# Rescheduling the split fp32 product pipeline: tile saves, bank release semaphore, mean/bias double buffering, and the final residual adds

A Trainium2 kernel in raw Bass, reviewed for correctness before it was run.

## The reference

~~~python
import numpy as np
import jax
import jax.numpy as jnp
def _softmax(x, axis=-1):
    return jax.nn.softmax(x, axis=axis)
def _gelu(x):
    return jax.nn.gelu(x, approximate=True)
def _silu(x):
    return jax.nn.silu(x)
def _sigmoid(x):
    return jax.nn.sigmoid(x)
def _layernorm(x, axis=-1, eps=1e-05):
    m = jnp.mean(x, axis=axis, keepdims=True)
    v = jnp.var(x, axis=axis, keepdims=True)
    return (x - m) / jnp.sqrt(v + eps)
def _scatter_add(tgt, idx, src, axis=0):
    return tgt.at[idx].add(src)
def _segment_sum(src, seg, n):
    return jax.ops.segment_sum(src, seg, n)
kernel_name = 'mk_cond_resid_d1_seqx_r2_4806c4'
def setup_inputs(seed: int=0):
    np.random.seed(seed)
    _w = jnp.asarray
    def _rec_inputs():
        import jax
        import jax.numpy as jnp
        _rk = jax.random.key(seed)
        x = 0.000341 + 1 * jax.random.normal(jax.random.fold_in(_rk, 1), (4, 1024, 512), jnp.float32)
        _lenS = 1024 - jax.random.randint(jax.random.fold_in(_rk, 7), (4,), 0, max(1, 1024 // 4) + 1, jnp.int32)
        _lenS2 = 1024 - jax.random.randint(jax.random.fold_in(_rk, 8), (4,), 0, max(1, 1024 // 4) + 1, jnp.int32)
        cond_512 = -0.003599 + 1.01223 * jax.random.normal(jax.random.fold_in(_rk, 11), (4, 256), jnp.float32)
        return (x, cond_512)
    x, cond_512 = _rec_inputs()
    def _L0_cond_setup():
        import jax, jax.numpy as jnp
        import numpy as np
        B, L, D = (8, 1024, 512)
        key = jax.random.key(seed)
        k0, k1, k2, k3 = jax.random.split(key, 4)
        hidden0 = jax.random.normal(k0, (B, D // 2), dtype=jnp.float32)
        hidden1 = jax.random.normal(k1, (B, D // 2), dtype=jnp.float32)
        x = jax.random.normal(k2, (B, L, D), dtype=jnp.float32)
        W = jax.random.normal(k3, (3 * D, D), dtype=jnp.float32) * (1.0 / np.sqrt(3 * D))
        b = jnp.zeros((D,), dtype=jnp.float32)
        return {'hidden0': hidden0, 'hidden1': hidden1, 'x': x, 'W': W, 'b': b}
    _L0_cond_all = _L0_cond_setup()
    _L0_cond_in = {k: v for k, v in _L0_cond_all.items() if k in ('W', 'b')}
    del _L0_cond_all
    return {'x': x, 'cond_512': cond_512, 'L0_cond_W': _L0_cond_in['W'], 'L0_cond_b': _L0_cond_in['b']}
def reference(x, cond_512, L0_cond_W, L0_cond_b):
    import jax
    import jax.numpy as jnp
    def _L0_cond_ref(hidden0, hidden1, x, W, b):
        import jax, jax.numpy as jnp
        import numpy as np
        B, L, D = (8, 1024, 512)
        hidden = jnp.concatenate([hidden0, hidden1], axis=-1)
        x_mean = jnp.mean(x, axis=1, keepdims=True)
        ones_L = jnp.ones((1, L, 1), dtype=x.dtype)
        fused = jnp.concatenate([x, x_mean * ones_L, hidden[:, None, :] * ones_L], axis=-1)
        relation = jax.nn.relu(jnp.einsum('bld,do->blo', fused, W) + b)
        return relation
    x = x + _L0_cond_ref(cond_512, cond_512, x, L0_cond_W, L0_cond_b)
    return x
_drawn_inputs = setup_inputs
def setup_inputs(seed=0):
    import zlib
    import numpy as np
    out = dict(_drawn_inputs(seed))
    spreads = {'L0_cond_b': (0.0, 0.1)}
    factors = {}
    for name, (base, spread) in spreads.items():
        noise = np.random.default_rng([zlib.crc32(name.encode()), seed]).standard_normal(out[name].shape)
        drawn = base * np.exp(spread * noise) if base else spread * noise
        out[name] = jnp.asarray(drawn.astype(out[name].dtype))
    for name, factor in factors.items():
        out[name] = (out[name] * factor).astype(out[name].dtype)
    return out
~~~

## The kernel before

This version passed the check below.

~~~python
from contextlib import ExitStack
import concourse.bass as bass
from concourse import mybir
F32 = mybir.dt.float32
F32R = mybir.dt.float32r
BF16 = mybir.dt.bfloat16
ALU = mybir.AluOpType
ACT = mybir.ActivationFunctionType
P = 128
Q = 32
NQ = P // Q
ORDER = (0, 2, 1, 3)
LOW, HIGH = (0, 1), (2, 3)
NL = 512
HL = NL // 2
LB = NL // Q
XT_BANKS = 2
Y_BANKS = 4
SLOTS = 4
RELU_RING = 8
BACK_RING = 4
WARM = 14
def build(nc, x, cond, w, bvec, out):
    B, L, D = x.shape
    C = cond.shape[1]
    NK = D // P
    H = L // NL
    G = B * H
    CK = C // P
    LAST = G - 1
    assert D == NK * P and D == NQ * NK * Q and H == 2 and w.shape == (3 * D, D) and 2 * C == D
    assert B == 4 and NK % XT_BANKS == 0 and NK == Y_BANKS == BACK_RING and RELU_RING == H * NK
    pieces = [(0, l, HL, k) for l in (0, HL) for k in range(NK)]
    pieces += [(g, 0, NL, k) for g in range(1, G) for k in range(NK)]
    def pieces_to(g):
        return NK * g + NK * (g > 0 if isinstance(g, int) else 1)
    tiles = [(g, t) for g in range(LAST) for t in range(NK)]
    SAVED = H * NK
    def steps_of_x(n, ahead):
        return 1 if SLOTS <= n // NK + ahead < G else 0
    xv = x.rearrange("b (h lb lm) (j e) -> (b h) j lm lb e", h=H, lm=Q, j=NQ)
    ov = out.rearrange("b (h lb lm) (j e) -> (b h) j lm lb e", h=H, lm=Q, j=NQ)
    NR = NL // P
    x_rows = x.rearrange("b (h r p) o -> (b h) p r o", h=H, p=P)
    out_rows = out.rearrange("b (h r p) o -> (b h) p r o", h=H, p=P)
    wv = w[0:2 * D, :].rearrange("(s j k m) o -> s j m k o", s=2, j=NQ, m=Q)
    w3v = w[2 * D:3 * D, :].rearrange("(r p k) o -> r p k o", r=2, k=CK)
    cv = cond.rearrange("b (j e) -> j b e", j=NQ)
    bias_line = nc.dram_tensor("bias_line", [D], F32).ap()
    def by_tile(rows):
        return rows.rearrange("p (j t m) -> p t j m", j=NQ, t=NK)
    def as_tiles(rows):
        return rows.rearrange("p t (j m) -> p t j m", j=NQ)
    with ExitStack() as ctx:
        def sb(name, shape, dt=F32):
            return ctx.enter_context(nc.sbuf_tensor(name, shape, dt))
        def psum(name, shape):
            return ctx.enter_context(nc.psum_tensor(name, shape, F32))
        def sem(name):
            return ctx.enter_context(nc.semaphore(name))
        xa = sb("xa", [P, G, LB, P])
        w1 = sb("w1", [P, NK, D])
        w2 = sb("w2", [P, NK, D])
        w3 = sb("w3", [P, 2, CK, D])
        w2x = sb("w2x", [P, D])
        ones = sb("ones", [P, Q])
        w1h = sb("w1h", [P, NK, NK, P], F32R)
        w1l = sb("w1l", [P, NK, NK, P], F32R)
        xh = sb("xh", [P, SLOTS, NK, NL], F32R)
        xl = sb("xl", [P, SLOTS, NK, NL], F32R)
        relu_t = sb("relu_t", [P, RELU_RING, NL])
        back = sb("back", [P, BACK_RING, LB, Q])
        cond_c = sb("cond_c", [P, Q, CK])
        cond_t = sb("cond_t", [P, CK, Q])
        b_row = sb("b_row", [P, P])
        xsum = sb("xsum", [P, G + 1, NK])
        bsum = sb("bsum", [P, NK])
        last_bias = sb("last_bias", [P, D])
        two_rows = sb("two_rows", [P, P])
        two_rows_r = sb("two_rows_r", [P, P], F32R)
        last_hl = sb("last_hl", [P, D // 2], F32R)
        const_row = sb("const_row", [P, P])
        bias_row = sb("bias_row", [P, P])
        bias = sb("bias", [P, B, NK, Q])
        warm = sb("warm", [P, NL], BF16)
        act_warm = sb("act_warm", [P, 1])
        ps_xt = psum("ps_xt", [P, XT_BANKS, NL])
        ps_y = psum("ps_y", [P, Y_BANKS, NL])
        ps_const = psum("ps_const", [P, NL])
        ps_mean = psum("ps_mean", [P, NL])
        x0_landed = [sem(f"x0_landed{h}") for h in range(2)]
        x_landed = [sem(f"x_landed{g}") for g in range(G)]
        w1_landed = [sem(f"w1_landed{k}") for k in range(NK - 1)]
        w2_landed, w3_landed = sem("w2_landed"), sem("w3_landed")
        cond_landed, b_landed = sem("cond_landed"), sem("b_landed")
        stored = sem("stored")
        warm_zeroed, cond_zeroed, ones_set = sem("warm_zeroed"), sem("cond_zeroed"), sem("ones_set")
        w1h_ready, w1l_ready = sem("w1h_ready"), sem("w1l_ready")
        cond_spread, const_summed, const_ready = sem("cond_spread"), sem("const_summed"), sem("const_ready")
        halves_summed, bsum_ready = sem("halves_summed"), sem("bsum_ready")
        w2x_step = sem("w2x_step")
        mean_done, bias_summed, bias_ready = sem("mean_done"), sem("bias_summed"), sem("bias_ready")
        xt_ready, xh_ready, xl_ready = sem("xt_ready"), sem("xh_ready"), sem("xl_ready")
        y_ready, y_saved, relu_done = sem("y_ready"), sem("y_saved"), sem("relu_done")
        turned_back, added = sem("turned_back"), sem("added")
        last_x_landed = sem("last_x_landed")
        bias_stored, last_bias_landed = sem("bias_stored"), sem("last_bias_landed")
        last_biased, last_added = sem("last_biased"), sem("last_added")
        rows_zeroed, rows_set, rows_ready = sem("rows_zeroed"), sem("rows_set"), sem("rows_ready")
        last_hi_ready, last_hl_ready = sem("last_hi_ready"), sem("last_hl_ready")
        def load_x0(eng, half, quadrants):
            lbs = slice(half * LB // 2, (half + 1) * LB // 2)
            for j in quadrants:
                eng.dma_start(xa[Q * j:Q * j + Q, 0, lbs], xv[0, j, :, lbs]).then_inc(x0_landed[half], 16)
        def load_x(eng, g, quadrants):
            for l in range(0, LB, LB // H):
                for j in quadrants:
                    eng.dma_start(xa[Q * j:Q * j + Q, g, l:l + LB // H], xv[g, j, :, l:l + LB // H]).then_inc(x_landed[g], 16)
        def load_w1(eng, first, end, quadrants):
            for j in quadrants:
                eng.dma_start(w1[Q * j:Q * j + Q, first:end], wv[0, j, :, first:end]).then_inc(w1_landed[first], 16)
        def load_w2(eng, quadrants):
            for j in quadrants:
                eng.dma_start(w2[Q * j:Q * j + Q], wv[1, j]).then_inc(w2_landed, 16)
        last_x = w3[:].rearrange("p r k o -> p (r k) o")
        def store_last(eng, r, cols, added_steps):
            eng.wait_ge(last_added, added_steps)
            eng.dma_start(out_rows[LAST, :, r, cols], last_x[:, r, cols]).then_inc(stored, 16)
        block = ctx.enter_context(nc.Block())
        @block.sync
        def _(sp):
            load_x0(sp, 0, LOW)
            load_w1(sp, 0, 1, LOW)
            load_w1(sp, 1, 2, LOW)
            load_w1(sp, 2, NK, LOW)
            load_x0(sp, 1, LOW)
            sp.wait_ge(cond_zeroed, 1)
            for j in range(NQ):
                sp.dma_start(cond_c[Q * j:Q * j + B], cv[j].rearrange("b (m k) -> b m k", k=CK)).then_inc(cond_landed, 16)
            load_x(sp, 1, ORDER)
            load_x(sp, 2, ORDER)
            load_w2(sp, ORDER)
            for j in range(NQ):
                sp.dma_start(b_row[Q * j:Q * j + Q], bvec[P * j:P * j + P].partition_broadcast(Q)).then_inc(b_landed, 16)
            load_x(sp, 3, ORDER)
            for r in range(2):
                sp.dma_start(w3[:, r], w3v[r]).then_inc(w3_landed, 16)
            for g in range(SLOTS, G):
                load_x(sp, g, ORDER)
            sp.wait_ge(const_summed, 1)
            for r in range(NR):
                sp.dma_start(last_x[:, r], x_rows[LAST, :, r]).then_inc(last_x_landed, 16)
            for g in range(LAST):
                if g == LAST - 2:
                    sp.wait_ge(bias_summed, B)
                    for j in range(NQ):
                        sp.dma_start(bias_line[P * j:P * j + P], bias_row[Q * j + B - 1]).then_inc(bias_stored, 16)
                    sp.wait_ge(bias_stored, 16 * NQ)
                    sp.dma_start(last_bias[:], bias_line.partition_broadcast(P)).then_inc(last_bias_landed, 16)
                sp.wait_ge(added, NK * (g + 1))
                for j in ORDER:
                    sp.dma_start(ov[g, j], xa[Q * j:Q * j + Q, g]).then_inc(stored, 16)
            for r in range(NR - 1):
                store_last(sp, r, slice(0, D), r + 1)
            store_last(sp, NR - 1, slice(D // 2, D), NR + 1)
            sp.wait_ge(stored, 16 * (NQ * LAST + NR + 1))
        @block.gpsimd
        def _(pool):
            nc.gpsimd.memset(cond_c[:], 0.0).then_inc(cond_zeroed, 1)
            for k in range(NK):
                pool.wait_ge(w1_landed[min(k, NK - 2)], 16 * NQ)
                pool.wait_ge(w1h_ready, k + 1)
                nc.gpsimd.tensor_tensor(as_tiles(w1l[:, k]), by_tile(w1[:, k]), as_tiles(w1h[:, k]),
                                        ALU.subtract).then_inc(w1l_ready, 1)
            def residual(g, t, n):
                pool.wait_ge(turned_back, n)
                rows = xa[:, g, :, Q * t:Q * t + Q]
                nc.gpsimd.tensor_tensor(rows, rows, back[:, t], ALU.add).then_inc(added, 1)
            with pool.Fori(0, LAST) as g:
                for t in range(NK):
                    residual(g, t, NK * g + t + 1)
        @block.scalar
        def _(act):
            load_x0(act, 0, HIGH)
            act.wait_ge(ones_set, 1)
            nc.scalar.activation(act_warm[:], ones[:, 0:1], ACT.Relu)
            load_w1(act, 0, 1, HIGH)
            load_w1(act, 1, 2, HIGH)
            load_w1(act, 2, NK, HIGH)
            load_x0(act, 1, HIGH)
            def w1_high(k):
                act.wait_ge(w1_landed[min(k, NK - 2)], 16 * NQ)
                nc.scalar.activation(as_tiles(w1h[:, k]), by_tile(w1[:, k]), ACT.Copy).then_inc(w1h_ready, 1)
            def x_high(n):
                g, l, nl, k = pieces[n]
                part = g + 1 if g else l // HL
                act.wait_ge(xt_ready, n + 1)
                nc.scalar.activation(xh[:, g % SLOTS, k, l:l + nl], ps_xt[:, n % XT_BANKS, 0:nl], ACT.Copy,
                                     accum_out=xsum[:, part, k:k + 1]).then_inc(xh_ready, 1)
            def save(n):
                act.wait_ge(y_ready, n + 1)
                nc.scalar.activation(relu_t[:, n % RELU_RING], ps_y[:, n % Y_BANKS], ACT.Copy).then_inc(y_saved, 1)
            def relu(n):
                g, t = tiles[n]
                products, slot = ps_y[:, t], n % RELU_RING
                if n < SAVED:
                    act.wait_ge(y_saved, n + 1)
                    products = relu_t[:, slot]
                else:
                    act.wait_ge(y_ready, n + 1)
                    act.wait_ge(turned_back, n + 1 - RELU_RING)
                if n % (H * NK) == 0:
                    act.wait_ge(bias_ready, g // H + 1)
                nc.scalar.activation(relu_t[:, slot], products, ACT.Relu,
                                     bias=bias[:, g // H, t, g // H:g // H + 1]).then_inc(relu_done, 1)
            x_high(0)
            x_high(1)
            w1_high(0)
            w1_high(1)
            for k in range(2, NK):
                x_high(k)
                w1_high(k)
            for n in range(NK, pieces_to(H) - 2):
                x_high(n)
            save(0)
            x_high(pieces_to(H) - 2)
            x_high(pieces_to(H) - 1)
            for n in range(1, NK):
                save(n)
            n_x = pieces_to(H)
            x_high(n_x)
            x_high(n_x + 1)
            save(NK)
            x_high(n_x + 2)
            x_high(n_x + 3)
            save(NK + 1)
            save(NK + 2)
            n_x += NK
            x_high(n_x)
            x_high(n_x + 1)
            save(NK + 3)
            x_high(n_x + 2)
            x_high(n_x + 3)
            n_x += NK
            assert n_x == pieces_to(SLOTS) and SAVED == 2 * NK
            for n in range(len(tiles)):
                relu(n)
                for _n in range(steps_of_x(n, 2)):
                    x_high(n_x)
                    n_x += 1
            act.wait_ge(rows_set, 2)
            nc.scalar.activation(two_rows_r[:], two_rows[:], ACT.Copy).then_inc(rows_ready, 1)
            act.wait_ge(last_bias_landed, 16)
            nc.scalar.activation(last_hl[:], last_bias[:, D // 2:D], ACT.Copy).then_inc(last_hi_ready, 1)
            store_last(act, NR - 1, slice(0, D // 2), NR)
        @block.vector
        def _(dve):
            def turn_x(n):
                g, l, nl, k = pieces[n]
                if k == 0:
                    if g == 0:
                        dve.wait_ge(x0_landed[l // HL], 16 * NQ)
                    else:
                        dve.wait_ge(x_landed[g], 16 * NQ * H)
                if n >= XT_BANKS:
                    dve.wait_ge(xl_ready, n + 1 - XT_BANKS)
                nc.vector.transpose(ps_xt[:, n % XT_BANKS, 0:nl],
                                    xa[:, g, l // Q:(l + nl) // Q, Q * k:Q * k + Q]).then_inc(xt_ready, 1)
            def x_low(n):
                g, l, nl, k = pieces[n]
                dve.wait_ge(xh_ready, n + 1)
                nc.vector.tensor_tensor(xl[:, g % SLOTS, k, l:l + nl], ps_xt[:, n % XT_BANKS, 0:nl],
                                        xh[:, g % SLOTS, k, l:l + nl], ALU.subtract).then_inc(xl_ready, 1)
            def turn_back(n):
                dve.wait_ge(relu_done, n + 1)
                if n >= BACK_RING:
                    dve.wait_ge(added, n + 1 - BACK_RING)
                nc.vector.transpose(back[:, n % BACK_RING], relu_t[:, n % RELU_RING].rearrange("p (lb om) -> p lb om", om=Q)
                                    ).then_inc(turned_back, 1)
            def mean_terms(b):
                if b == 0:
                    nc.vector.tensor_tensor(xsum[:, 1], xsum[:, 0], xsum[:, 1], ALU.add).then_inc(halves_summed, 1)
                    dve.wait_ge(w2_landed, 16 * NQ)
                    dve.wait_ge(halves_summed, 1)
                else:
                    dve.wait_ge(mean_done, b)
                    dve.wait_ge(w2x_step, NK * b)
                nc.vector.tensor_tensor(bsum[:], xsum[:, H * b + 1], xsum[:, H * b + 2], ALU.add).then_inc(bsum_ready, 1)
                dve.wait_ge(bsum_ready, b + 1)
                nc.vector.tensor_scalar(w2x[:], w2[:, 0], bsum[:, 0:1], None, ALU.mult).then_inc(w2x_step, 1)
                for k in range(1, NK):
                    dve.wait_ge(w2x_step, NK * b + k)
                    nc.vector.scalar_tensor_tensor(out=w2x[:], in0=w2[:, k], scalar=bsum[:, k:k + 1], in1=w2x[:],
                                                   op0=ALU.mult, op1=ALU.add).then_inc(w2x_step, 1)
            def last_rows(step, r, y, cols):
                biased = relu_t[:, NK + r, cols]
                dve.wait_ge(y_ready, NK * LAST + step)
                nc.vector.tensor_tensor(biased, y, last_bias[:, cols], ALU.add).then_inc(last_biased, 1)
                dve.wait_ge(last_biased, step)
                nc.vector.scalar_tensor_tensor(out=last_x[:, r, cols], in0=biased, scalar=0.0, in1=last_x[:, r, cols],
                                               op0=ALU.max, op1=ALU.add).then_inc(last_added, 1)
            def sum_bias(b):
                dve.wait_ge(mean_done, b + 1)
                nc.vector.scalar_tensor_tensor(out=bias_row[:], in0=ps_mean[:, 0:P], scalar=1.0 / L, in1=const_row[:],
                                               op0=ALU.mult, op1=ALU.add).then_inc(bias_summed, 1)
                dve.wait_ge(bias_summed, b + 1)
                nc.vector.transpose(bias[:, b], bias_row[:].rearrange("p (t b) -> p t b", b=Q)).then_inc(bias_ready, 1)
            def turn_and_split(first, end):
                for n in range(first, end):
                    early = n + 1 < end and pieces[n + 1][3] > 0
                    if early:
                        turn_x(n + 1)
                    x_low(n)
                    if n + 1 < end and not early:
                        turn_x(n + 1)
            nc.vector.memset(warm[:], 0.0).then_inc(warm_zeroed, 1)
            nc.vector.memset(ones[:], 1.0).then_inc(ones_set, 1)
            nc.vector.memset(two_rows[:], 0.0).then_inc(rows_zeroed, 1)
            dve.wait_ge(rows_zeroed, 1)
            for p in (0, P // 2):
                nc.vector.memset(two_rows[p:p + 1], 1.0).then_inc(rows_set, 1)
            turn_x(0)
            turn_and_split(0, pieces_to(1))
            dve.wait_ge(cond_landed, 16 * NQ)
            nc.vector.transpose(cond_t[:], cond_c[:].rearrange("p m k -> p k m")).then_inc(cond_spread, 1)
            turn_x(pieces_to(1))
            turn_and_split(pieces_to(1), pieces_to(H))
            turn_x(pieces_to(H))
            turn_and_split(pieces_to(H), pieces_to(H + 1))
            mean_terms(0)
            n_x = pieces_to(H + 1)
            turn_x(n_x)
            turn_and_split(n_x, n_x + NK)
            dve.wait_ge(const_summed, 1)
            dve.wait_ge(b_landed, 16 * NQ)
            nc.vector.tensor_tensor(const_row[:], ps_const[:, 0:P], b_row[:], ALU.add).then_inc(const_ready, 1)
            dve.wait_ge(const_ready, 1)
            sum_bias(0)
            mean_terms(1)
            n_x = pieces_to(SLOTS)
            for n in range(len(tiles)):
                if n == 2:
                    sum_bias(1)
                elif n == NK * (H + 1):
                    sum_bias(2)
                elif n == NK * H * (B - 1):
                    sum_bias(B - 1)
                turn_back(n)
                for _n in range(steps_of_x(n, 3)):
                    if n % NK == 0:
                        turn_x(n_x)
                    if n % NK < NK - 1:
                        turn_x(n_x + 1)
                    x_low(n_x)
                    n_x += 1
                if n // NK + SLOTS - 1 < G and n // NK > 0 and n // NK % H == 0 and n % NK == NK - 1:
                    mean_terms(n // NK // H + 1)
            dve.wait_ge(last_bias_landed, 16)
            dve.wait_ge(last_x_landed, 16 * NR)
            for r in range(NR - 1):
                if r == NR - 2:
                    low = slice(P // 2, P)
                    dve.wait_ge(last_hi_ready, 1)
                    nc.vector.tensor_tensor(last_hl[low], last_bias[low, D // 2:D], last_hl[low], ALU.subtract).then_inc(last_hl_ready, 1)
                last_rows(r + 1, r, ps_y[:, r].rearrange("p (t j m) -> p j t m", t=NK, j=NQ), slice(0, D))
            last_rows(NR, NR - 1, ps_y[:, NR - 1, 0:D // 2], slice(0, D // 2))
            dve.wait_ge(y_ready, NK * LAST + NR + 1)
            rest = last_x[:, NR - 1, D // 2:D]
            nc.vector.scalar_tensor_tensor(out=rest, in0=ps_y[:, 0, 0:D // 2], scalar=0.0, in1=rest,
                                           op0=ALU.max, op1=ALU.add).then_inc(last_added, 1)
        @block.tensor
        def _(pe):
            pe.wait_ge(warm_zeroed, 1)
            for _n in range(WARM):
                nc.tensor.matmul(ps_mean[:], warm[:, 0:P], warm[:], start=True, stop=True)
            def mm(t, ls, lhs, rhs, start=False, stop=False):
                return nc.tensor.matmul(ps_y[:, t, ls], lhs, rhs, start=start, stop=stop, skip_group_check=True)
            def product(slot, k, t, ls=slice(0, NL)):
                mm(t, ls, w1h[:, k, t], xh[:, slot, k, ls], start=(k == 0))
                mm(t, ls, w1h[:, k, t], xl[:, slot, k, ls])
                return mm(t, ls, w1l[:, k, t], xh[:, slot, k, ls], stop=(k == NK - 1))
            def tile(g, slot, t):
                for k in range(NK):
                    if t == 0:
                        pe.wait_ge(xl_ready, pieces_to(g) + k + 1)
                    last = product(slot, k, t)
                last.then_inc(y_ready, 1)
            def mean_bias(b):
                pe.wait_ge(w2x_step, NK * b + NK)
                for j in range(NQ):
                    last = nc.tensor.matmul(ps_mean[Q * j:Q * j + Q, 0:P], ones[:, 0:Q], w2x[:, P * j:P * j + P], start=True, stop=True)
                last.then_inc(mean_done, 1)
            def group0_low(half, k):
                ls = slice(half * HL, (half + 1) * HL)
                if half == 0:
                    pe.wait_ge(w1l_ready, k + 1)
                for t in range(NK):
                    mm(t, ls, w1l[:, k, t], xh[:, 0, k, ls])
            for half in range(2):
                ls = slice(half * HL, (half + 1) * HL)
                for k in range(NK):
                    pe.wait_ge(xh_ready, NK * half + k + 1)
                    if half == 0:
                        pe.wait_ge(w1h_ready, k + 1)
                    if half == 1 and k == NK - 1:
                        pe.wait_ge(xl_ready, NK * H)
                        for t in range(NK):
                            mm(t, ls, w1h[:, k, t], xh[:, 0, k, ls])
                            mm(t, ls, w1h[:, k, t], xl[:, 0, k, ls])
                            mm(t, ls, w1l[:, k, t], xh[:, 0, k, ls], stop=True).then_inc(y_ready, 1)
                        break
                    for t in range(NK):
                        mm(t, ls, w1h[:, k, t], xh[:, 0, k, ls], start=(half == 0 and k == 0))
                    pe.wait_ge(xl_ready, NK * half + k + 1)
                    for t in range(NK):
                        mm(t, ls, w1h[:, k, t], xl[:, 0, k, ls])
                    if half == 0 and k > 0:
                        group0_low(half, k - 1)
                    elif half == 1:
                        group0_low(half, k)
                if half == 0:
                    group0_low(half, NK - 1)
            for t in range(NK):
                pe.wait_ge(y_saved, t + 1)
                tile(1, 1, t)
            def const_product():
                pe.wait_ge(cond_spread, 1)
                pe.wait_ge(w3_landed, 16 * 2)
                for r in range(2):
                    for k in range(CK):
                        for j in range(NQ):
                            last = nc.tensor.matmul(ps_const[Q * j:Q * j + Q, 0:P], cond_t[:, k], w3[:, r, k, P * j:P * j + P],
                                                    start=(r == 0 and k == 0), stop=(r == 1 and k == CK - 1))
                last.then_inc(const_summed, 1)
            for t in range(NK):
                pe.wait_ge(y_saved, NK + t + 1)
                for k in range(NK):
                    if t == 0:
                        pe.wait_ge(xl_ready, pieces_to(H) + k + 1)
                    elif t == 1 and k == NK // 2:
                        const_product()
                        mean_bias(0)
                    last = product(H % SLOTS, k, t)
                last.then_inc(y_ready, 1)
                if t == 2:
                    pe.wait_ge(bias_ready, 1)
                    mean_bias(1)
            with pe.Fori(1, B - 1) as b:
                for t in range(NK):
                    pe.wait_ge(relu_done, NK * H * b + t + 1)
                    tile(H * b + 1, (H * b + 1) % SLOTS, t)
                for t in range(NK):
                    pe.wait_ge(relu_done, NK * (H * b + 1) + t + 1)
                    tile(H * b + H, (H * b + H) % SLOTS, t)
                    if t == 2:
                        pe.wait_ge(bias_ready, b + 1)
                        mean_bias(b + 1)
            def last_product(y, k, r, cols_h, cols_l, start, stop):
                rows = slice(P * r, P * r + P)
                slot = LAST % SLOTS
                nc.tensor.matmul(y, xh[:, slot, k, rows], cols_h, start=start, stop=False, skip_group_check=True)
                nc.tensor.matmul(y, xh[:, slot, k, rows], cols_l, start=False, stop=False, skip_group_check=True)
                return nc.tensor.matmul(y, xl[:, slot, k, rows], cols_h, start=False, stop=stop, skip_group_check=True)
            for r in range(NR - 1):
                pe.wait_ge(relu_done, NK * (LAST - 1) + r + 1)
                for k in range(NK):
                    if r == 0:
                        pe.wait_ge(xl_ready, pieces_to(LAST) + k + 1)
                    last = last_product(ps_y[:, r], k, r, w1h[:, k], w1l[:, k], k == 0, k == NK - 1)
                last.then_inc(y_ready, 1)
            for half in range(2):
                if half == 0:
                    pe.wait_ge(relu_done, NK * LAST)
                else:
                    pe.wait_ge(last_biased, 1)
                y = ps_y[:, (NR - 1) * (1 - half), 0:D // 2]
                if half == 1:
                    pe.wait_ge(rows_ready, 1)
                    pe.wait_ge(last_hl_ready, 1)
                    nc.tensor.matmul(y, two_rows_r[:], last_hl[:], start=True, stop=False, skip_group_check=True)
                for k in range(NK):
                    js = slice(half * NQ // 2, (half + 1) * NQ // 2)
                    cols_h = w1h[:, k].rearrange("p t (j m) -> p j t m", j=NQ)[:, js]
                    cols_l = w1l[:, k].rearrange("p t (j m) -> p j t m", j=NQ)[:, js]
                    last = last_product(y, k, NR - 1, cols_h, cols_l, k == 0 and half == 0, k == NK - 1)
                last.then_inc(y_ready, 1)
_INS = ['x', 'cond_512', 'L0_cond_W', 'L0_cond_b']
_OUTS = [((4, 1024, 512), 'float32')]
def kernel(**inputs):
    import numpy as _np
    import concourse.bacc as _bacc
    from concourse import mybir as _mybir
    from concourse.bass_utils import run_bass_kernel_spmd as _run
    nc = _bacc.Bacc("TRN2", target_bir_lowering=False, num_devices=1)
    arrays, args = {}, []
    for name in _INS:
        a = _np.ascontiguousarray(inputs[name])
        arrays[f"in_{name}_dram"] = a
        args.append(nc.dram_tensor(f"in_{name}_dram", a.shape, _mybir.dt.from_np(a.dtype), kind="ExternalInput").ap())
    for i, (shape, dtype) in enumerate(_OUTS):
        dt = _mybir.dt.from_np(_np.dtype(dtype))
        args.append(nc.dram_tensor(f"out_{i}_dram", shape, dt, kind="ExternalOutput").ap())
    build(nc, *args)
    r = _run(nc, [arrays], core_ids=[0])
    return r.results[0]["out_0_dram"]
~~~

## The change

The kernel computes x + relu([x, mean, cond]·W + b) with fp32r high/low split products, and this version reorders the pipeline so that TensorE waits less. Twelve tiles rather than eight are saved out of PSUM before their bias exists, the first four into the spent `w1` buffer. A single counter `y_free` tells TensorE when a bank may be reused. The batch-mean products alternate between two `w2x` halves and two PSUM banks, part of the first weight split and the last two residual adds move to VectorE, and the last bias row goes out and back on the ScalarE queue.

~~~diff
--- before.py
+++ after.py
@@ -34,11 +34,13 @@
     pieces += [(g, 0, NL, k) for g in range(1, G) for k in range(NK)]
     def pieces_to(g):
         return NK * g + NK * (g > 0 if isinstance(g, int) else 1)
     tiles = [(g, t) for g in range(LAST) for t in range(NK)]
-    SAVED = H * NK
-    def steps_of_x(n, ahead):
-        return 1 if SLOTS <= n // NK + ahead < G else 0
+    DVE_ADDS = 2
+    SAVED = 3 * NK
+    X_TURNS = range(2, 2 + NK * (G - SLOTS))
+    MEANS_AT = ((2 * H, 3, 1), (3 * H, 2, 2))
+    X_ROUNDS = (*range(6, 6 + 2 * NK), *range(4 * NK, 6 * NK))
     xv = x.rearrange("b (h lb lm) (j e) -> (b h) j lm lb e", h=H, lm=Q, j=NQ)
     ov = out.rearrange("b (h lb lm) (j e) -> (b h) j lm lb e", h=H, lm=Q, j=NQ)
     NR = NL // P
     x_rows = x.rearrange("b (h r p) o -> (b h) p r o", h=H, p=P)
@@ -46,8 +48,9 @@
     wv = w[0:2 * D, :].rearrange("(s j k m) o -> s j m k o", s=2, j=NQ, m=Q)
     w3v = w[2 * D:3 * D, :].rearrange("(r p k) o -> r p k o", r=2, k=CK)
     cv = cond.rearrange("b (j e) -> j b e", j=NQ)
     bias_line = nc.dram_tensor("bias_line", [D], F32).ap()
+    DVE_T = NK // 2
     def by_tile(rows):
         return rows.rearrange("p (j t m) -> p t j m", j=NQ, t=NK)
     def as_tiles(rows):
         return rows.rearrange("p t (j m) -> p t j m", j=NQ)
@@ -61,9 +64,9 @@
         xa = sb("xa", [P, G, LB, P])
         w1 = sb("w1", [P, NK, D])
         w2 = sb("w2", [P, NK, D])
         w3 = sb("w3", [P, 2, CK, D])
-        w2x = sb("w2x", [P, D])
+        w2x = sb("w2x", [P, 2, D])
         ones = sb("ones", [P, Q])
         w1h = sb("w1h", [P, NK, NK, P], F32R)
         w1l = sb("w1l", [P, NK, NK, P], F32R)
         xh = sb("xh", [P, SLOTS, NK, NL], F32R)
@@ -94,16 +97,16 @@
         w2_landed, w3_landed = sem("w2_landed"), sem("w3_landed")
         cond_landed, b_landed = sem("cond_landed"), sem("b_landed")
         stored = sem("stored")
         warm_zeroed, cond_zeroed, ones_set = sem("warm_zeroed"), sem("cond_zeroed"), sem("ones_set")
-        w1h_ready, w1l_ready = sem("w1h_ready"), sem("w1l_ready")
+        w1h_ready, w1h_rest_ready, w1l_ready = sem("w1h_ready"), sem("w1h_rest_ready"), sem("w1l_ready")
         cond_spread, const_summed, const_ready = sem("cond_spread"), sem("const_summed"), sem("const_ready")
         halves_summed, bsum_ready = sem("halves_summed"), sem("bsum_ready")
         w2x_step = sem("w2x_step")
         mean_done, bias_summed, bias_ready = sem("mean_done"), sem("bias_summed"), sem("bias_ready")
         xt_ready, xh_ready, xl_ready = sem("xt_ready"), sem("xh_ready"), sem("xl_ready")
-        y_ready, y_saved, relu_done = sem("y_ready"), sem("y_saved"), sem("relu_done")
-        turned_back, added = sem("turned_back"), sem("added")
+        y_ready, y_free, relu_done = sem("y_ready"), sem("y_free"), sem("relu_done")
+        turned_back, added, late_added = sem("turned_back"), sem("added"), sem("late_added")
         last_x_landed = sem("last_x_landed")
         bias_stored, last_bias_landed = sem("bias_stored"), sem("last_bias_landed")
         last_biased, last_added = sem("last_biased"), sem("last_added")
         rows_zeroed, rows_set, rows_ready = sem("rows_zeroed"), sem("rows_set"), sem("rows_ready")
@@ -122,23 +125,33 @@
         def load_w2(eng, quadrants):
             for j in quadrants:
                 eng.dma_start(w2[Q * j:Q * j + Q], wv[1, j]).then_inc(w2_landed, 16)
         last_x = w3[:].rearrange("p r k o -> p (r k) o")
+        def place(n):
+            return w1[:, n] if n < NK else relu_t[:, (n - NK) % RELU_RING]
+        def store_bias(eng):
+            eng.wait_ge(bias_summed, B)
+            eng.dma_start(bias_line.rearrange("(j e) -> j e", j=NQ), bias_row[B - 1:P:Q]).then_inc(bias_stored, 16)
+        def spread_bias(eng):
+            eng.wait_ge(bias_stored, 16)
+            eng.dma_start(last_bias[:], bias_line.partition_broadcast(P)).then_inc(last_bias_landed, 16)
         def store_last(eng, r, cols, added_steps):
             eng.wait_ge(last_added, added_steps)
             eng.dma_start(out_rows[LAST, :, r, cols], last_x[:, r, cols]).then_inc(stored, 16)
+        def mean_bank(b):
+            return (ps_mean, ps_const)[b % 2]
         block = ctx.enter_context(nc.Block())
         @block.sync
         def _(sp):
             load_x0(sp, 0, LOW)
             load_w1(sp, 0, 1, LOW)
             load_w1(sp, 1, 2, LOW)
-            load_w1(sp, 2, NK, LOW)
             load_x0(sp, 1, LOW)
+            load_w1(sp, 2, NK, ORDER)
+            load_x(sp, 1, ORDER)
             sp.wait_ge(cond_zeroed, 1)
             for j in range(NQ):
                 sp.dma_start(cond_c[Q * j:Q * j + B], cv[j].rearrange("b (m k) -> b m k", k=CK)).then_inc(cond_landed, 16)
-            load_x(sp, 1, ORDER)
             load_x(sp, 2, ORDER)
             load_w2(sp, ORDER)
             for j in range(NQ):
                 sp.dma_start(b_row[Q * j:Q * j + Q], bvec[P * j:P * j + P].partition_broadcast(Q)).then_inc(b_landed, 16)
@@ -150,15 +163,13 @@
             sp.wait_ge(const_summed, 1)
             for r in range(NR):
                 sp.dma_start(last_x[:, r], x_rows[LAST, :, r]).then_inc(last_x_landed, 16)
             for g in range(LAST):
-                if g == LAST - 2:
-                    sp.wait_ge(bias_summed, B)
-                    for j in range(NQ):
-                        sp.dma_start(bias_line[P * j:P * j + P], bias_row[Q * j + B - 1]).then_inc(bias_stored, 16)
-                    sp.wait_ge(bias_stored, 16 * NQ)
-                    sp.dma_start(last_bias[:], bias_line.partition_broadcast(P)).then_inc(last_bias_landed, 16)
-                sp.wait_ge(added, NK * (g + 1))
+                if g < LAST - 1:
+                    sp.wait_ge(added, NK * (g + 1))
+                else:
+                    sp.wait_ge(added, NK * LAST - DVE_ADDS)
+                    sp.wait_ge(late_added, DVE_ADDS)
                 for j in ORDER:
                     sp.dma_start(ov[g, j], xa[Q * j:Q * j + Q, g]).then_inc(stored, 16)
             for r in range(NR - 1):
                 store_last(sp, r, slice(0, D), r + 1)
@@ -169,84 +180,98 @@
             nc.gpsimd.memset(cond_c[:], 0.0).then_inc(cond_zeroed, 1)
             for k in range(NK):
                 pool.wait_ge(w1_landed[min(k, NK - 2)], 16 * NQ)
                 pool.wait_ge(w1h_ready, k + 1)
+                if k == 0:
+                    pool.wait_ge(w1h_rest_ready, 1)
                 nc.gpsimd.tensor_tensor(as_tiles(w1l[:, k]), by_tile(w1[:, k]), as_tiles(w1h[:, k]),
                                         ALU.subtract).then_inc(w1l_ready, 1)
             def residual(g, t, n):
                 pool.wait_ge(turned_back, n)
                 rows = xa[:, g, :, Q * t:Q * t + Q]
                 nc.gpsimd.tensor_tensor(rows, rows, back[:, t], ALU.add).then_inc(added, 1)
-            with pool.Fori(0, LAST) as g:
+            with pool.Fori(0, LAST - 1) as g:
                 for t in range(NK):
                     residual(g, t, NK * g + t + 1)
+            for t in range(NK - DVE_ADDS):
+                residual(LAST - 1, t, NK * (LAST - 1) + t + 1)
         @block.scalar
         def _(act):
             load_x0(act, 0, HIGH)
             act.wait_ge(ones_set, 1)
             nc.scalar.activation(act_warm[:], ones[:, 0:1], ACT.Relu)
             load_w1(act, 0, 1, HIGH)
             load_w1(act, 1, 2, HIGH)
-            load_w1(act, 2, NK, HIGH)
             load_x0(act, 1, HIGH)
             def w1_high(k):
                 act.wait_ge(w1_landed[min(k, NK - 2)], 16 * NQ)
-                nc.scalar.activation(as_tiles(w1h[:, k]), by_tile(w1[:, k]), ACT.Copy).then_inc(w1h_ready, 1)
+                ts = slice(0, NK if k else DVE_T)
+                nc.scalar.activation(as_tiles(w1h[:, k])[:, ts], by_tile(w1[:, k])[:, ts], ACT.Copy).then_inc(w1h_ready, 1)
             def x_high(n):
                 g, l, nl, k = pieces[n]
                 part = g + 1 if g else l // HL
                 act.wait_ge(xt_ready, n + 1)
                 nc.scalar.activation(xh[:, g % SLOTS, k, l:l + nl], ps_xt[:, n % XT_BANKS, 0:nl], ACT.Copy,
                                      accum_out=xsum[:, part, k:k + 1]).then_inc(xh_ready, 1)
             def save(n):
                 act.wait_ge(y_ready, n + 1)
-                nc.scalar.activation(relu_t[:, n % RELU_RING], ps_y[:, n % Y_BANKS], ACT.Copy).then_inc(y_saved, 1)
+                if n < NK:
+                    act.wait_ge(w1l_ready, n + 1)
+                nc.scalar.activation(place(n), ps_y[:, n % Y_BANKS], ACT.Copy).then_inc(y_free, 1)
             def relu(n):
                 g, t = tiles[n]
-                products, slot = ps_y[:, t], n % RELU_RING
+                products = ps_y[:, t]
                 if n < SAVED:
-                    act.wait_ge(y_saved, n + 1)
-                    products = relu_t[:, slot]
+                    act.wait_ge(y_free, n + 1)
+                    products = place(n)
                 else:
                     act.wait_ge(y_ready, n + 1)
                     act.wait_ge(turned_back, n + 1 - RELU_RING)
                 if n % (H * NK) == 0:
                     act.wait_ge(bias_ready, g // H + 1)
-                nc.scalar.activation(relu_t[:, slot], products, ACT.Relu,
-                                     bias=bias[:, g // H, t, g // H:g // H + 1]).then_inc(relu_done, 1)
+                nc.scalar.activation(place(n), products, ACT.Relu,
+                                     bias=bias[:, g // H, t, g // H:g // H + 1]).then_inc(relu_done if n < SAVED else y_free, 1)
             x_high(0)
+            w1_high(0)
             x_high(1)
-            w1_high(0)
             w1_high(1)
-            for k in range(2, NK):
-                x_high(k)
-                w1_high(k)
-            for n in range(NK, pieces_to(H) - 2):
+            for n in range(2, NK + 2):
                 x_high(n)
-            save(0)
-            x_high(pieces_to(H) - 2)
-            x_high(pieces_to(H) - 1)
-            for n in range(1, NK):
-                save(n)
+            w1_high(2)
+            x_high(NK + 2)
+            w1_high(3)
+            x_high(NK + 3)
+            n_x = pieces_to(1)
+            for k in range(NK):
+                x_high(n_x + k)
+                save(k)
             n_x = pieces_to(H)
             x_high(n_x)
             x_high(n_x + 1)
             save(NK)
             x_high(n_x + 2)
+            save(NK + 1)
             x_high(n_x + 3)
-            save(NK + 1)
             save(NK + 2)
-            n_x += NK
+            save(NK + 3)
+            n_x = pieces_to(H + 1)
             x_high(n_x)
             x_high(n_x + 1)
-            save(NK + 3)
+            save(2 * NK)
             x_high(n_x + 2)
             x_high(n_x + 3)
-            n_x += NK
-            assert n_x == pieces_to(SLOTS) and SAVED == 2 * NK
+            save(2 * NK + 1)
+            save(2 * NK + 2)
+            n_x = pieces_to(SLOTS)
             for n in range(len(tiles)):
+                if n == NK:
+                    save(2 * NK + 3)
+                if n == NK * (LAST - 1):
+                    store_bias(act)
+                elif n == NK * (LAST - 1) + 2:
+                    spread_bias(act)
                 relu(n)
-                for _n in range(steps_of_x(n, 2)):
+                if n in X_ROUNDS:
                     x_high(n_x)
                     n_x += 1
             act.wait_ge(rows_set, 2)
             nc.scalar.activation(two_rows_r[:], two_rows[:], ACT.Copy).then_inc(rows_ready, 1)
@@ -271,38 +296,45 @@
                 dve.wait_ge(xh_ready, n + 1)
                 nc.vector.tensor_tensor(xl[:, g % SLOTS, k, l:l + nl], ps_xt[:, n % XT_BANKS, 0:nl],
                                         xh[:, g % SLOTS, k, l:l + nl], ALU.subtract).then_inc(xl_ready, 1)
             def turn_back(n):
-                dve.wait_ge(relu_done, n + 1)
+                if n < SAVED:
+                    dve.wait_ge(relu_done, n + 1)
+                else:
+                    dve.wait_ge(y_free, n + 1)
                 if n >= BACK_RING:
                     dve.wait_ge(added, n + 1 - BACK_RING)
-                nc.vector.transpose(back[:, n % BACK_RING], relu_t[:, n % RELU_RING].rearrange("p (lb om) -> p lb om", om=Q)
+                nc.vector.transpose(back[:, n % BACK_RING], place(n).rearrange("p (lb om) -> p lb om", om=Q)
                                     ).then_inc(turned_back, 1)
             def mean_terms(b):
                 if b == 0:
                     nc.vector.tensor_tensor(xsum[:, 1], xsum[:, 0], xsum[:, 1], ALU.add).then_inc(halves_summed, 1)
                     dve.wait_ge(w2_landed, 16 * NQ)
                     dve.wait_ge(halves_summed, 1)
                 else:
-                    dve.wait_ge(mean_done, b)
                     dve.wait_ge(w2x_step, NK * b)
+                    if b > 1:
+                        dve.wait_ge(mean_done, b - 1)
+                total = w2x[:, b % 2]
                 nc.vector.tensor_tensor(bsum[:], xsum[:, H * b + 1], xsum[:, H * b + 2], ALU.add).then_inc(bsum_ready, 1)
                 dve.wait_ge(bsum_ready, b + 1)
-                nc.vector.tensor_scalar(w2x[:], w2[:, 0], bsum[:, 0:1], None, ALU.mult).then_inc(w2x_step, 1)
+                nc.vector.tensor_scalar(total, w2[:, 0], bsum[:, 0:1], None, ALU.mult).then_inc(w2x_step, 1)
                 for k in range(1, NK):
                     dve.wait_ge(w2x_step, NK * b + k)
-                    nc.vector.scalar_tensor_tensor(out=w2x[:], in0=w2[:, k], scalar=bsum[:, k:k + 1], in1=w2x[:],
+                    nc.vector.scalar_tensor_tensor(out=total, in0=w2[:, k], scalar=bsum[:, k:k + 1], in1=total,
                                                    op0=ALU.mult, op1=ALU.add).then_inc(w2x_step, 1)
             def last_rows(step, r, y, cols):
-                biased = relu_t[:, NK + r, cols]
+                biased = relu_t[:, r, cols]
                 dve.wait_ge(y_ready, NK * LAST + step)
                 nc.vector.tensor_tensor(biased, y, last_bias[:, cols], ALU.add).then_inc(last_biased, 1)
                 dve.wait_ge(last_biased, step)
                 nc.vector.scalar_tensor_tensor(out=last_x[:, r, cols], in0=biased, scalar=0.0, in1=last_x[:, r, cols],
                                                op0=ALU.max, op1=ALU.add).then_inc(last_added, 1)
             def sum_bias(b):
                 dve.wait_ge(mean_done, b + 1)
-                nc.vector.scalar_tensor_tensor(out=bias_row[:], in0=ps_mean[:, 0:P], scalar=1.0 / L, in1=const_row[:],
+                if b > 0:
+                    dve.wait_ge(bias_ready, b)
+                nc.vector.scalar_tensor_tensor(out=bias_row[:], in0=mean_bank(b)[:, 0:P], scalar=1.0 / L, in1=const_row[:],
                                                op0=ALU.mult, op1=ALU.add).then_inc(bias_summed, 1)
                 dve.wait_ge(bias_summed, b + 1)
                 nc.vector.transpose(bias[:, b], bias_row[:].rearrange("p (t b) -> p t b", b=Q)).then_inc(bias_ready, 1)
             def turn_and_split(first, end):
@@ -319,43 +351,56 @@
             dve.wait_ge(rows_zeroed, 1)
             for p in (0, P // 2):
                 nc.vector.memset(two_rows[p:p + 1], 1.0).then_inc(rows_set, 1)
             turn_x(0)
-            turn_and_split(0, pieces_to(1))
+            turn_x(1)
+            dve.wait_ge(w1_landed[0], 16 * NQ)
+            nc.vector.tensor_copy(as_tiles(w1h[:, 0])[:, DVE_T:NK], by_tile(w1[:, 0])[:, DVE_T:NK]).then_inc(w1h_rest_ready, 1)
+            x_low(0)
+            turn_x(2)
+            turn_and_split(1, 2)
+            turn_and_split(2, pieces_to(1))
+            turn_x(pieces_to(1))
+            turn_and_split(pieces_to(1), pieces_to(H))
             dve.wait_ge(cond_landed, 16 * NQ)
             nc.vector.transpose(cond_t[:], cond_c[:].rearrange("p m k -> p k m")).then_inc(cond_spread, 1)
-            turn_x(pieces_to(1))
-            turn_and_split(pieces_to(1), pieces_to(H))
             turn_x(pieces_to(H))
             turn_and_split(pieces_to(H), pieces_to(H + 1))
             mean_terms(0)
             n_x = pieces_to(H + 1)
             turn_x(n_x)
             turn_and_split(n_x, n_x + NK)
+            mean_terms(1)
             dve.wait_ge(const_summed, 1)
             dve.wait_ge(b_landed, 16 * NQ)
             nc.vector.tensor_tensor(const_row[:], ps_const[:, 0:P], b_row[:], ALU.add).then_inc(const_ready, 1)
             dve.wait_ge(const_ready, 1)
             sum_bias(0)
-            mean_terms(1)
+            sum_bias(1)
             n_x = pieces_to(SLOTS)
             for n in range(len(tiles)):
-                if n == 2:
-                    sum_bias(1)
-                elif n == NK * (H + 1):
+                if n == X_TURNS[2 * NK]:
                     sum_bias(2)
-                elif n == NK * H * (B - 1):
-                    sum_bias(B - 1)
+                elif n == X_TURNS[-1] + 5:
+                    sum_bias(3)
                 turn_back(n)
-                for _n in range(steps_of_x(n, 3)):
-                    if n % NK == 0:
+                if n >= len(tiles) - DVE_ADDS:
+                    g, t = tiles[n]
+                    rows = xa[:, g, :, Q * t:Q * t + Q]
+                    dve.wait_ge(turned_back, n + 1)
+                    nc.vector.tensor_tensor(rows, rows, back[:, t], ALU.add).then_inc(late_added, 1)
+                if n in X_TURNS:
+                    k = X_TURNS.index(n) % NK
+                    if k == 0:
                         turn_x(n_x)
-                    if n % NK < NK - 1:
+                    if k < NK - 1:
                         turn_x(n_x + 1)
                     x_low(n_x)
                     n_x += 1
-                if n // NK + SLOTS - 1 < G and n // NK > 0 and n // NK % H == 0 and n % NK == NK - 1:
-                    mean_terms(n // NK // H + 1)
+                    if n_x == pieces_to(SLOTS + H):
+                        mean_terms(2)
+                    elif n_x == pieces_to(SLOTS + 2 * H):
+                        mean_terms(3)
             dve.wait_ge(last_bias_landed, 16)
             dve.wait_ge(last_x_landed, 16 * NR)
             for r in range(NR - 1):
                 if r == NR - 2:
@@ -385,44 +430,57 @@
                         pe.wait_ge(xl_ready, pieces_to(g) + k + 1)
                     last = product(slot, k, t)
                 last.then_inc(y_ready, 1)
             def mean_bias(b):
+                if b == 1:
+                    pe.wait_ge(const_ready, 1)
+                elif b > 1:
+                    pe.wait_ge(bias_ready, b - 1)
                 pe.wait_ge(w2x_step, NK * b + NK)
                 for j in range(NQ):
-                    last = nc.tensor.matmul(ps_mean[Q * j:Q * j + Q, 0:P], ones[:, 0:Q], w2x[:, P * j:P * j + P], start=True, stop=True)
+                    last = nc.tensor.matmul(mean_bank(b)[Q * j:Q * j + Q, 0:P], ones[:, 0:Q], w2x[:, b % 2, P * j:P * j + P], start=True, stop=True)
                 last.then_inc(mean_done, 1)
-            def group0_low(half, k):
-                ls = slice(half * HL, (half + 1) * HL)
-                if half == 0:
-                    pe.wait_ge(w1l_ready, k + 1)
+            def group0(k, ls, w, x, start=False):
                 for t in range(NK):
-                    mm(t, ls, w1l[:, k, t], xh[:, 0, k, ls])
+                    if start and t == DVE_T:
+                        pe.wait_ge(w1h_rest_ready, 1)
+                    mm(t, ls, w[:, k, t], x[:, 0, k, ls], start=start)
             for half in range(2):
                 ls = slice(half * HL, (half + 1) * HL)
-                for k in range(NK):
+                for k in range(NK // 2):
                     pe.wait_ge(xh_ready, NK * half + k + 1)
                     if half == 0:
                         pe.wait_ge(w1h_ready, k + 1)
-                    if half == 1 and k == NK - 1:
-                        pe.wait_ge(xl_ready, NK * H)
-                        for t in range(NK):
-                            mm(t, ls, w1h[:, k, t], xh[:, 0, k, ls])
-                            mm(t, ls, w1h[:, k, t], xl[:, 0, k, ls])
-                            mm(t, ls, w1l[:, k, t], xh[:, 0, k, ls], stop=True).then_inc(y_ready, 1)
-                        break
+                    group0(k, ls, w1h, xh, start=(half == 0 and k == 0))
+                    pe.wait_ge(xl_ready, NK * half + k + 1)
+                    group0(k, ls, w1h, xl)
+                    if half == 1:
+                        group0(k, ls, w1l, xh)
+                if half == 0:
+                    for k in range(NK // 2):
+                        pe.wait_ge(w1l_ready, k + 1)
+                        group0(k, ls, w1l, xh)
+            for k in range(NK // 2, NK):
+                pe.wait_ge(w1h_ready, k + 1)
+                pe.wait_ge(xl_ready, NK + k + 1)
+                if k < NK - 1:
+                    group0(k, slice(0, NL), w1h, xh)
+                    group0(k, slice(0, NL), w1h, xl)
+                    pe.wait_ge(w1l_ready, k + 1)
+                    group0(k, slice(0, NL), w1l, xh)
+                else:
+                    pe.wait_ge(w1l_ready, k + 1)
                     for t in range(NK):
-                        mm(t, ls, w1h[:, k, t], xh[:, 0, k, ls], start=(half == 0 and k == 0))
-                    pe.wait_ge(xl_ready, NK * half + k + 1)
-                    for t in range(NK):
-                        mm(t, ls, w1h[:, k, t], xl[:, 0, k, ls])
-                    if half == 0 and k > 0:
-                        group0_low(half, k - 1)
-                    elif half == 1:
-                        group0_low(half, k)
-                if half == 0:
-                    group0_low(half, NK - 1)
-            for t in range(NK):
-                pe.wait_ge(y_saved, t + 1)
+                        product(0, k, t).then_inc(y_ready, 1)
+            pe.wait_ge(y_free, 2)
+            for k in range(NK):
+                pe.wait_ge(xl_ready, pieces_to(1) + k + 1)
+                for t in (0, 1):
+                    last = product(1, k, t)
+                    if k == NK - 1:
+                        last.then_inc(y_ready, 1)
+            for t in (2, 3):
+                pe.wait_ge(y_free, t + 1)
                 tile(1, 1, t)
             def const_product():
                 pe.wait_ge(cond_spread, 1)
                 pe.wait_ge(w3_landed, 16 * 2)
@@ -432,46 +490,45 @@
                             last = nc.tensor.matmul(ps_const[Q * j:Q * j + Q, 0:P], cond_t[:, k], w3[:, r, k, P * j:P * j + P],
                                                     start=(r == 0 and k == 0), stop=(r == 1 and k == CK - 1))
                 last.then_inc(const_summed, 1)
             for t in range(NK):
-                pe.wait_ge(y_saved, NK + t + 1)
+                pe.wait_ge(y_free, NK + t + 1)
                 for k in range(NK):
                     if t == 0:
                         pe.wait_ge(xl_ready, pieces_to(H) + k + 1)
-                    elif t == 1 and k == NK // 2:
+                    elif t == 2 and k == NK // 2:
                         const_product()
                         mean_bias(0)
+                    elif t == 3 and k == 1:
+                        mean_bias(1)
                     last = product(H % SLOTS, k, t)
                 last.then_inc(y_ready, 1)
-                if t == 2:
-                    pe.wait_ge(bias_ready, 1)
-                    mean_bias(1)
-            with pe.Fori(1, B - 1) as b:
+            for g in range(H + 1, LAST):
                 for t in range(NK):
-                    pe.wait_ge(relu_done, NK * H * b + t + 1)
-                    tile(H * b + 1, (H * b + 1) % SLOTS, t)
-                for t in range(NK):
-                    pe.wait_ge(relu_done, NK * (H * b + 1) + t + 1)
-                    tile(H * b + H, (H * b + H) % SLOTS, t)
-                    if t == 2:
-                        pe.wait_ge(bias_ready, b + 1)
-                        mean_bias(b + 1)
+                    pe.wait_ge(y_free, NK * (g - 1) + t + 1)
+                    for k in range(NK):
+                        if t == 0:
+                            pe.wait_ge(xl_ready, pieces_to(g) + k + 1)
+                        elif (g, t, k) in MEANS_AT:
+                            mean_bias(g // H)
+                        last = product(g % SLOTS, k, t)
+                    last.then_inc(y_ready, 1)
             def last_product(y, k, r, cols_h, cols_l, start, stop):
                 rows = slice(P * r, P * r + P)
                 slot = LAST % SLOTS
                 nc.tensor.matmul(y, xh[:, slot, k, rows], cols_h, start=start, stop=False, skip_group_check=True)
                 nc.tensor.matmul(y, xh[:, slot, k, rows], cols_l, start=False, stop=False, skip_group_check=True)
                 return nc.tensor.matmul(y, xl[:, slot, k, rows], cols_h, start=False, stop=stop, skip_group_check=True)
             for r in range(NR - 1):
-                pe.wait_ge(relu_done, NK * (LAST - 1) + r + 1)
+                pe.wait_ge(y_free, NK * (LAST - 1) + r + 1)
                 for k in range(NK):
                     if r == 0:
                         pe.wait_ge(xl_ready, pieces_to(LAST) + k + 1)
                     last = last_product(ps_y[:, r], k, r, w1h[:, k], w1l[:, k], k == 0, k == NK - 1)
                 last.then_inc(y_ready, 1)
             for half in range(2):
                 if half == 0:
-                    pe.wait_ge(relu_done, NK * LAST)
+                    pe.wait_ge(y_free, NK * LAST)
                 else:
                     pe.wait_ge(last_biased, 1)
                 y = ps_y[:, (NR - 1) * (1 - half), 0:D // 2]
                 if half == 1:
~~~

## The check

The check is the build for the chip, then a run in the instruction-level simulator with its race detector on. The run must end, and the outputs must be finite and agree with the reference within bounds. The ways it can end:

A. it passes
B. a data race: two accesses to the same memory (SBUF, PSUM or DRAM) that nothing orders, a PSUM bank conflict among them
C. a semaphore race: a wait that different increments can meet, or an increment or clear that is not ordered with a wait and can change what the wait sees
D. deadlock or hang: instructions wait on each other for ever, whether the build finds the cycle, the simulator stops, or the run times out
E. NaN or inf turns up in an output or on the way
F. wrong values: finite, but they differ from the reference by more than the check allows
G. a read of memory that was never written or still holds another tile's data, or an access out of bounds
H. the build refuses the kernel: no space, an operand or instruction that the hardware rules do not allow, or a check of the builder such as low-precision accumulation
I. the chip stops the program with an error

## The review, before the run

Sizes: NK=4, G=8, LAST=7, 28 tiles, 36 pieces, SAVED=12. X_TURNS is 2..17; X_ROUNDS is 6..13 and 16..23.

**Bank release.** Only ScalarE increments `y_free`: saves 0..11 give 1..12, and `relu(12..27)` give 13..28. `save(11)` comes at n=4, before `relu(12)`, so the order holds. TensorE waits 2, 3, 4 for group 1, 5..8 for group 2, `NK * (g - 1) + t + 1` for groups 3..6, and 25..28 at the tail. Each value names the last reader of that bank. `y_ready` reaches 28 before the last group.

**Save slots.** `place(0..3)` is `w1[:, n]`. `save` waits `w1l_ready` n+1. Pool reached that count only after `w1h_ready` and, for k=0, `w1h_rest_ready`, so all three readers of `w1` are finished. Tiles 4..11 take fresh `relu_t` slots 0..7. From n=12 the slot belonged to tile n-8, covered by `turned_back >= n + 1 - RELU_RING`. The tail's `relu_t[:, r]` held tiles 20..23, already turned back.

**Deadlock between ScalarE and VectorE.** For n=2..9, VectorE's `x_low(18+n)` needs ScalarE round n+4. For n=10..17 it needs round n+6, whose relu wants `turned_back >= n-1`, while n+1 is already there. TensorE's tile n+6 wants `y_free` n+3, also met. Its group is at most 5, whose pieces end at 27, finished before n=10.

`sum_bias(2)` at n=10 needs `mean_bias(2)` at (4,3,1), which needs `relu(15)` and `w2x_step` 12, both reachable. `relu(16)` needs `bias_ready` 3 from that same `sum_bias(2)`. `sum_bias(3)` at n=22 needs (6,2,2), hence `relu(22)` and `mean_terms(3)`, issued after n=17. `store_bias` and `relu(24)` come later. Early on, `relu(0)` needs `bias_ready` 1. That needs tile (2,2)'s `const_product` and `mean_bias(0)`, and neither depends on `save(11)`.

**x slots.** Group 4 overwrites slot 0 after ScalarE saw `y_ready` 12. Group 7 overwrites slot 3 after `relu(15)` saw 16. VectorE inherits this through `xh_ready`.

**Means.** `mean_bias(1)` reuses `ps_const` after `const_ready`. For b of 2 and 3, `bias_ready` b-1 frees the bank and `mean_done` b-1 frees the `w2x` half. `bias_row` is guarded by `bias_ready` b. Groups 4, 5 and 6, 7 have their sums before `mean_terms(2)` and `mean_terms(3)`.

**Group 0 product.** The start on columns 0:256 clears the whole bank's bits (the Trainium skill, PSUM page), so the second half's first matmul overwrites. The full-width k=2 and k=3 products then accumulate everywhere. All three split terms occur once for each k and half. `xl_ready` 7 and 8 cover both halves.

**First weight split.** ScalarE writes tiles 0..1 and VectorE tiles 2..3 of `w1h[:, 0]`, disjoint. TensorE waits `w1h_rest_ready` at `t == DVE_T`. The copy casts fp32 to F32R as the ScalarE copy did.

**Final adds.** Pool makes 24+2 `added`, VectorE 2 `late_added`, and SP waits 26 and 2. Their columns of `xa[:, 6]` are disjoint but interleaved, and nothing orders the two engines there. That is safe only if accesses are compared by exact bytes. `back` slots wait on `added`, and the add waits on its own `turned_back`.

**DMA.** `w1_landed[2]` gets four quadrants from SP alone, 64. `stored` totals 33·16 as before. `bias_row[B - 1:P:Q]` selects rows 3, 35, 67, 99 by a partition step of 32 in dim 0, the dimension a DMA takes partitions from. One completion of 16 matches `bias_stored`.

**Space.** About 210,200 bytes per partition against about 212,800 (the Trainium skill, SBUF page: about 208 KiB), with `w2x` grown by 2 KB. PSUM stays at eight banks.

Least trusted: the stepped slice `bias_row[B - 1:P:Q]`, then the interleaved late adds.

A 86%, B 4%, C 1%, D 3%, E 0.5%, F 2%, G 0.5%, H 2.5%, I 0.5%.

Forecast: A.

## The result

The version passed the check. It also gave the right result on a Trainium2 chip.

## Why

No earlier try and no run with a part left out is shown, so the explanation rests on the code and the pass. The slips named below were not run.

**One counter for free banks.** `y_free` is incremented only by ScalarE, in tile order: saves 0 to 11 give 1 to 12, and `relu(12)` to `relu(27)` give 13 to 28. `save(2 * NK + 3)` sits under `if n == NK`, ahead of `relu(12)`, so the order holds. `y_free` n+1 therefore always means that bank n % 4 has been read. `pe.wait_ge(y_free, NK * (g - 1) + t + 1)` asks for exactly the previous group's reader of that bank. Had `relu(0)` to `relu(11)` also counted into `y_free`, TensorE could have restarted banks early. The conditional `relu_done if n < SAVED else y_free` prevents that.

**Room for twelve saves.** `place` has four `w1` blocks and eight ring slots, exactly 12. A thirteenth save would have gone into the slot of tile 4, which is free only once that tile has been turned back. Writing into `w1` is ordered twice. `save` waits `w1l_ready`. In addition, the first `y_ready` increment comes after `pe.wait_ge(w1l_ready, k + 1)` with k = 3, so all four splits are finished by then.

**The place of `sum_bias(2)`.** This placement has no slack. `mean_terms(2)` is issued when `n_x` reaches 28, at the end of VectorE trip n = 9. `sum_bias(2)` stands at the head of trip 10. Later in trip 10 comes `x_low(28)`, which needs `x_high(28)`. ScalarE issues that in round 16, behind `relu(16)`, and `relu(16)` waits for `bias_ready` 3.

One trip earlier, VectorE would wait in `sum_bias(2)` for `mean_done` 3. TensorE would hold that in `mean_bias(2)`, waiting for `w2x_step` 12, which VectorE produces only after the point where it stands.

One trip later, VectorE would wait in `x_low(28)` for ScalarE. ScalarE would wait in `relu(16)` for a `sum_bias(2)` that lies after `x_low(28)` in VectorE's code. With the call at the head of a trip and the rest of the code unchanged, trip 10 is the only one that works.

On TensorE, `(2 * H, 3, 1)` is also in the last possible tile. That tile needs `y_free` 16, from `relu(15)`. The next tile needs 17, from `relu(16)`, which itself waits for this mean.

**Two banks and two halves for the means.** `mean_bias(1)` overwrites `ps_const` only after `pe.wait_ge(const_ready, 1)`. For b of 2 and 3, `pe.wait_ge(bias_ready, b - 1)` shows that `sum_bias(b - 2)` has read the same bank. `dve.wait_ge(mean_done, b - 1)` frees the `w2x` half. Without the `const_ready` wait, the mean product could have replaced the constant term before it was read.

**Group 0.** Only the first matmul of each bank carries `start`, on columns 0 to 255 at k = 0. The second half's first matmul has no `start`, so it does not clear the written bits under the first half's sums, and later products still add to them. The k = 2 and k = 3 products run full width after `xl_ready` 7 and 8, so both halves are split.

**Late adds.** Pool gives 24 + 2 `added` and VectorE gives 2 `late_added`. SP waits for 26 and 2 before storing group 6. Keeping the old wait of 28 on `added` would have hung.

**Not settled.** Pool's last two adds and VectorE's two are not ordered with each other. Their columns are disjoint, and the pass shows no complaint, but not whether they overlapped in time. Neither the time saved nor the numerical margin is shown.

## On a chip

The Trainium skill's DMA page lists access patterns that build and run yet mis-address on the chip when a later dimension steps partitions, so a pattern like `bias_row[B - 1:P:Q]` deserves a run there; its step is in dim 0, the dimension from which a DMA takes partitions. The chip's result was right, but nothing shown says how often it was run, so orders that depend on engine timing rest on the semaphores in the code.

## The review in hindsight

The forecast was right. The step that decided it was the walk through the loop on ScalarE, VectorE and TensorE: "For n=10..17 it needs round n+6, whose relu wants `turned_back >= n-1`, while n+1 is already there", joined with "`relu(16)` needs `bias_ready` 3 from that same `sum_bias(2)`". With the count of `y_free`, this ruled out two failures that the change invites, a deadlock around `sum_bias(2)` and a bank reused too early.

Two things were left thin. The review showed that `sum_bias(2)` is reachable at n = 10 but not that 10 is the only trip that works; it put its least trust in the stepped slice and the late adds instead. It also traced `relu(0)` but not the `sum_bias(1)` that now stands ahead of `turn_back(0)`. That one needs `mean_bias(1)` in tile (2,3), which needs `y_free` 8 from `save(7)`, `const_ready` and `w2x_step` 8. All of these come earlier in their engines' code, so the conclusion stands.

## What to carry to other kernels

When a wait moves inside an in-order queue, work out its window: the earliest trip at which everything it needs has been issued, and the latest trip before something on the same queue depends on its result, directly or through another engine. Here one such window was a single trip wide. When several semaphores become one counter, check that one engine makes all increments in the order of the waits. When a spent buffer becomes storage, find the wait that covers every former reader.
